# A change to a kernel

A Trainium2 kernel in raw Bass. Each change is traced through the code before it is run; then its result is given, and at the end why.

## The inputs

From the reference program:

~~~python
kernel_name = 'mk_conv_attn_hybrid_d2_conv_nchw128_1196d4'
~~~

The reference program's inputs, by name, type and shape:

~~~text
x: float32 [4, 128, 64, 64]
L0_conv_w_reduce: float32 [32, 128]
L0_conv_b_reduce: float32 [32]
L0_conv_w_span: float32 [392, 32]
L0_conv_b_span: float32 [392]
L1_attn_w_qkv: float32 [384, 128]
L1_attn_w_proj: float32 [128, 128]
L1_attn_b_proj: float32 [128]
L1_ffn_sigma: float32 [16]
L1_ffn_phi: float32 [4096, 16]
L1_ffn_M_u: float32 [4, 3, 128, 128]
L1_ffn_M_phi_plus: float32 [4, 16, 128, 128]
L1_ffn_M_phi_minus: float32 [4, 16, 128, 128]
L1_ffn_log_weights: float32 [4]
L1_ffn_gumbel: float32 [4]
~~~

## The kernel

This version passes the check below. Parts that the changes do not touch are left out, as marked.

~~~python
from contextlib import ExitStack
import concourse.bass as bass
from concourse import mybir
F32 = mybir.dt.float32
F16 = mybir.dt.float16
I32 = mybir.dt.int32
ALU = mybir.AluOpType
ACT = mybir.ActivationFunctionType
AX = mybir.AxisListType
P = 128
B = 4
IMG = 64
T = IMG * IMG
CH = 512
NCH = T // CH
ROWS = CH // IMG
KS = 7
DIL = 2
PAD = 6
GC = 8
CG = P // GC
# ... lines 22 to 30 stand in the diff
GN_CH = 4
GN_EPS = 1e-5
LN_EPS = 1e-5
HEADS = 4
HD = P // HEADS
WIN = 64
NW = CH // WIN
NPAIR = NW // 2
NEG = -10000.0
NK = 16
NE = 4
AR = 3
HALF = T // 2
NGRP = HALF // CH
DFT_N = 384
BINS = DFT_N // 2
DB = DFT_N // P
PIECES = HALF // P
SEG = 2 * P
SEGS_N = HALF // SEG
FILT_SCALE = 128.0
U_SCALE = 32.0
MAGIC = 1.5 * 2.0 ** 23
PI = 3.141592653589793
SIN = (-1.0 / 6, 1.0 / 120, -1.0 / 5040, 1.0 / 362880, -1.0 / 39916800)
VK = 3 * NK
PLANE = 16 * VK * 2
F_RI = 2 * PLANE
F_HL = 2 * F_RI
F_BIN = 2 * F_HL
PIECE = 2 * B * P
U_HL = PIECES * PIECE
U_RI = 2 * U_HL
U_BIN = 2 * U_RI
GROUPS = ((4, 4, 16, 4, 0), (2, 2, 8, 8, 1), (1, 1, 4, 16, 2), (0, 1, 2, 16, 3))
def program(nc, x, w_reduce, b_reduce, w_span, b_span, w_qkv, w_proj, b_proj,
# ... lines 67 to 74 left out
    top = ExitStack()
    with top:
        def sb(name, shape, dt=F32, on=top):
            return on.enter_context(nc.sbuf_tensor(name, shape, dt))
        def ps(name, shape, on):
            return on.enter_context(nc.psum_tensor(name, shape, F32))
        def sem(name):
            return top.enter_context(nc.semaphore(name))
        weights = sb("weights", [P, 8, P])
        ident = weights[:, 0]
        averager = weights[:, 1]
        gn_avg = weights[:, 2]
        eps_col = sb("eps_col", [P, 1])
        one_row = weights[0:1, 7]
# ... lines 89 to 94 left out
        X = sb("X", [P, B, T], on=stX)
        x_in = sem("x_in")
        st0 = ExitStack()
        with st0:
# ... lines 99 to 147 left out
            with nc.Block() as block:
                @block.sync
                def _(sp):
                    sp.dma_start(h_raw[1:P], bass.AP(phi.tensor, NK, [[2 * NK, P - 1], [SEG * NK, PIECES], [1, VK]])).then_inc(phi_ld, 16)
                    sp.dma_start(h_raw[0:1, 1:PIECES], bass.AP(phi.tensor, (SEG - 1) * NK, [[1, 1], [SEG * NK, PIECES - 1], [1, VK]])).then_inc(phi_ld, 16)
                    sp.dma_start(h_raw[0:1, 0:1, NK:VK], bass.AP(phi.tensor, 0, [[1, 1], [1, 1], [1, 2 * NK]])).then_inc(phi_ld, 16)
                    sp.dma_start(gate_in[:, 0], bass.AP(log_weights.tensor, 0, [[0, P], [1, NE]])).then_inc(gate_ld, 16)
# ... lines 155 to 174 left out
                def _(pool):
# ... lines 176 to 199 left out
                def _(pe):
                    pe.wait_ge(consts, 5)
                    pe.wait_ge(phi_rowmax, 1)
                    nc.tensor.transpose(psB[0:1, :], phi_m[:, 0:1], ident[:]).then_inc(phi_maxT, 1)
                    pe.wait_ge(phi_max, 1)
                    nc.tensor.matmul(psB[:, 0:1], one_row[:], phi_m[0:1, 1:2], start=True, stop=True).then_inc(phi_bc, 1)
# ... lines 206 to 208 left out
                    nc.tensor.transpose(psA[:, 3], wp_raw[:], ident[:]).then_inc(wT_ready, 1)
                    pe.wait_ge(wave_ready, 1)
                    for d in range(DB):
                        for half in range(2):
                            at = d * SEG + half * P
                            last = nc.tensor.transpose(psT[:, at // CH, at % CH:at % CH + P],
                                                       wave[:, 1 + half, d * P:(d + 1) * P], ident[:])
                    last.then_inc(wave_T, 1)
                    pe.wait_ge(phi_scaled, 1)
                    pe.wait_ge(h_zero, 2)
                    for n in range(8):
# ... lines 220 to 223 left out
                        for j in range(3):
                            first = j + s
                            last = nc.tensor.matmul(psF[0:BINS // 2, n % 4, 0:8 * VK],
                                                    wave[:, j, wh * BINS + ri:(wh + 1) * BINS:2],
                                                    h_n[:, first:first + 15:2], start=(j == 0), stop=(j == 2))
                        last.then_inc(filt_mm, 1)
                @block.scalar
                def _(act):
                    act.wait_ge(wave_T, 1)
                    flat = inv[:].rearrange("p d r -> p (d r)")
                    nc.scalar.activation(flat[:, 0:CH], psT[:, 0], ACT.Copy, scale=2.0 / DFT_N).then_inc(inv_ready, 1)
                    nc.scalar.activation(flat[:, CH:], psT[:, 1, 0:DB * SEG - CH], ACT.Copy, scale=2.0 / DFT_N).then_inc(inv_ready, 1)
                    for n in range(8):
                        wh, s, ri = n // 4, n // 2 % 2, n % 2
                        act.wait_ge(filt_mm, n + 1)
                        src = psF[0:BINS // 2, n % 4, 0:8 * VK]
                        span = slice((7 + s) * VK, (15 + s) * VK)
                        nc.scalar.activation(filt_v[:, wh, 0, 0, s, span, ri], src, ACT.Copy)
                        nc.scalar.activation(filt_v[:, wh, 0, 1, s, span, 1 - ri], src, ACT.Copy,
                                             scale=-1.0 if ri else 1.0).then_inc(filt_hi, 1)
# ... lines 244 to 250 left out
                def _(dve):
# ... lines 252 to 257 left out
                    def link(ins):
                        n[0] += 1
                        ins.then_inc(v0, 1)
                        dve.wait_ge(v0, n[0])
# ... lines 262 to 267 left out
                    nc.vector.tensor_reduce(phi_m[0:1, 1:2], psB[0:1, :], AX.X, ALU.max).then_inc(phi_max, 1)
                    dve.wait_ge(counted, 3)
                    chain(nc.vector.tensor_copy(idx32[:], idx[:]))
                    for j in range(3):
                        last = nc.vector.scalar_tensor_tensor(out=ang[:, j], in0=odd, scalar=lag[:, j:j + 1], in1=quarter,
# ... lines 273 to 277 left out
                    flat, sq = ang[:].rearrange("p j w -> p (j w)"), turns[:].rearrange("p j w -> p (j w)")
# ... lines 279 to 285 left out
                    nc.vector.scalar_tensor_tensor(out=poly, in0=poly, scalar=1.0, in1=flat, op0=ALU.add,
                                                   op1=ALU.mult).then_inc(wave_ready, 1)
# ... lines 288 to 290 left out
                    nc.vector.tensor_scalar(h_n[:, 2:], h_raw[:], phi_m[:, 3:4], FILT_SCALE, ALU.mult,
                                            ALU.mult).then_inc(phi_scaled, 1)
                    for n_ in range(8):
                        wh, s, ri = n_ // 4, n_ // 2 % 2, n_ % 2
                        dve.wait_ge(filt_hi, n_ + 1)
                        src = psF[0:BINS // 2, n_ % 4, 0:8 * VK]
                        span = slice((7 + s) * VK, (15 + s) * VK)
                        nc.vector.tensor_tensor(filt_v[:, wh, 1, 0, s, span, ri], src, filt_v[:, wh, 0, 0, s, span, ri],
                                                ALU.subtract)
                        nc.vector.scalar_tensor_tensor(out=filt_v[:, wh, 1, 1, s, span, 1 - ri], in0=src,
                                                       scalar=-1.0 if ri else 1.0,
                                                       in1=filt_v[:, wh, 0, 1, s, span, 1 - ri], op0=ALU.mult,
                                                       op1=ALU.subtract).then_inc(filt_lo, 1)
                    dve.wait_ge(gate_ld, 48)
                    link(nc.vector.tensor_tensor(gate_t[:, 0], gate_in[:, 0], gate_in[:, 1], ALU.add))
                    link(nc.vector.tensor_reduce(gate_s[:, 0:1], gate_t[:, 0], AX.X, ALU.max))
                    link(nc.vector.tensor_scalar(gate_t[:, 1], gate_t[:, 0], gate_s[:, 0:1], None, ALU.subtract))
                    link(nc.vector.memset(gate_s[:, 4:5], 1.0))
                    dve.wait_ge(expd, 1)
                    link(nc.vector.tensor_reduce(gate_s[:, 1:2], gate_t[:, 2], AX.X, ALU.add))
                    link(nc.vector.reciprocal(gate_s[:, 2:3], gate_s[:, 1:2]))
                    link(nc.vector.tensor_scalar(gate_t[:, 3], gate_t[:, 2], gate_s[:, 2:3], None, ALU.mult))
                    link(nc.vector.tensor_reduce(gate_s[:, 3:4], gate_t[:, 3], AX.X, ALU.max))
                    link(nc.vector.tensor_scalar(gate_t[:, 4], gate_t[:, 3], gate_s[:, 3:4], None, ALU.is_equal))
                    for i in range(NE):
                        link(nc.vector.tensor_tensor(gate_t[:, 5, i:i + 1], gate_t[:, 4, i:i + 1], gate_s[:, 4:5], ALU.mult))
                        link(nc.vector.tensor_tensor(gate_s[:, 4:5], gate_s[:, 4:5], gate_t[:, 5, i:i + 1], ALU.subtract))
                    link(nc.vector.tensor_tensor(gate_t[:, 6], gate_t[:, 5], gate_t[:, 3], ALU.subtract))
                    link(nc.vector.tensor_tensor(gate[:], gate_t[:, 6], gate_t[:, 3], ALU.add))
                    link(nc.vector.tensor_scalar(phi_m[:, 4:5], phi_m[:, 2:3], 1.0 / (FILT_SCALE * U_SCALE), None, ALU.mult))
                    dve.wait_ge(sigd, 2)
                    for i in range(NE):
                        link(nc.vector.tensor_scalar(mix[:, i], sig_in[:, 2], gate[:, i:i + 1], phi_m[:, 4:5],
                                                     ALU.mult, ALU.mult))
                    dve.wait_ge(wT_ready, 1)
                    nc.vector.tensor_copy(wqkvT[:], psA[:, 0:3])
# ... lines 327 to 355 stand in the diff
            ws_T = sem("ws_T")
            wr_ready = sem("wr_ready")
            span_rowmax = sem("span_rowmax")
            span_maxT = sem("span_maxT")
            span_max = sem("span_max")
# ... lines 361 to 388 stand in the diff
                    for n in range(3):
                        sp.dma_start(wr_raw[n * CR:(n + 1) * CR], w_reduce).then_inc(cw_in, 16)
                        sp.dma_start(bred[n * CR:(n + 1) * CR, 0:1], b_reduce.rearrange("(c a) -> c a", a=1)).then_inc(cw_in, 16)
                        sp.dma_start(ws_raw[:, :, n], w_span.rearrange("(t r) o -> r t o", r=98)).then_inc(cw_in, 16)
# ... lines 393 to 502 stand in the diff
                        ins.then_inc(v1, 1)
                        dve.wait_ge(v1, n[0])
                    dve.wait_ge(cw_in, 160)
                    link(nc.vector.tensor_reduce(rnorm[:, 0:1], wr_raw[:], AX.X, ALU.add, apply_absolute_value=True))
                    link(nc.vector.tensor_scalar(bred[:, 1:2], bred[:, 0:1], -1.0, None, ALU.mult))
                    link(nc.vector.tensor_tensor(rnorm[:, 1:2], bred[:, 0:1], bred[:, 1:2], ALU.max))
                    link(nc.vector.tensor_tensor(rnorm[:, 2:3], rnorm[:, 0:1], rnorm[:, 1:2], ALU.add))
                    link(nc.vector.tensor_scalar(rnorm[:, 2:3], rnorm[:, 2:3], 1e-30, None, ALU.max))
                    link(nc.vector.reciprocal(rnorm[:, 3:4], rnorm[:, 2:3]))
                    nc.vector.tensor_scalar(wr_n[:], wr_raw[:], rnorm[:, 3:4], RED_SCALE, ALU.mult, ALU.mult)
# ... lines 513 to 541 stand in the diff
                            last = nc.vector.bn_stats(bn[:, b, c], X[:, b, c * CH:(c + 1) * CH])
                    link(last)
                    for b in range(B):
                        last = nc.vector.bn_aggr(cstat[:, b], bn[:, b])
# ... lines 546 to 596 stand in the diff
        XN = sb("XN", [P, B, 2 + T], on=stN)
        mean_col = sb("mean_col", [P, NCH, NCH], on=stN)
        spread = sb("spread", [NCH, NCH, P], on=stN)
        mats_v = mats.rearrange("i p (k z) -> p i k z", k=NK)
        def layer_norm(name, matrices):
            st = ExitStack()
            with st:
                sq = shared[:, 0:2 * CH].rearrange("p (s c) -> p s c", s=2)
                var_sb = shared[0:NCH, 2 * CH:3 * CH]
                rstd = shared[0:NCH, 3 * CH:4 * CH]
                psM = ps(f"{name}_psM", [P, 3, CH], st)
                psV = ps(f"{name}_psV", [NCH, CH], st)
                psS = ps(f"{name}_psS", [P, 3, CH], st)
                mean_ready, centred, squared, summed = (sem(f"{name}_{s}") for s in ("mean", "centred", "squared", "summed"))
                rooted, inverted, spread_out, normed, pads = (sem(f"{name}_{s}") for s in ("rooted", "inverted", "spread", "normed", "pads"))
                if matrices:
                    m_raw = shared[:, 4 * CH:8 * CH].rearrange("p (s a i c) -> p s a i c", s=2, a=2, i=NE)
                    mt = shared[:, 8 * CH:12 * CH].rearrange("p (s i q c) -> p s i q c", s=2, i=NE, q=2)
                    raw_in = [sem("raw_in0"), sem("raw_in1")]
                    raw_used = sem("raw_used")
                    mt_step = sem("mt_step")
                    mats_out = [sem("mats_out0"), sem("mats_out1")]
                with nc.Block() as block:
                    if matrices:
                        @block.sync
                        def _(sp):
                            def load(k):
                                for sign, m in enumerate((m_plus, m_minus)):
                                    sp.dma_start(m_raw[:, k % 2, sign], bass.AP(m.tensor, k * (P * P), [[P, P], [NK * P * P, NE], [1, P]])).then_inc(raw_in[k % 2], 16)
# ... lines 626 to 639 left out
                    def _(pool):
# ... lines 641 to 649 left out
                        if matrices:
                            for k in range(NK):
# ... lines 652 to 655 left out
                                for q in range(2):
                                    nc.gpsimd.tensor_tensor(mt[:, s, :, q], m_raw[:, s, 0], m_raw[:, s, 1],
                                                            ALU.subtract if q else ALU.add).then_inc(raw_used, 1)
                                pool.wait_ge(raw_used, 2 * (k + 1))
                                for e in range(NE):
                                    nc.gpsimd.tensor_scalar(mt[:, s, e], mt[:, s, e], mix[:, e, k:k + 1], None,
                                                            ALU.mult).then_inc(mt_step, 1)
                                for e in range(1, NE):
                                    pool.wait_ge(mt_step, k * (2 * NE - 1) + NE + e - 1)
                                    nc.gpsimd.tensor_tensor(mt[:, s, e], mt[:, s, e], mt[:, s, e - 1],
                                                            ALU.add).then_inc(mt_step, 1)
                    @block.tensor
                    def _(pe):
                        pe.sem_inc(summed, 1)
                        pe.wait_ge(pads, 5)
                        pe.sem_inc(spread_out, 1)
                        with pe.Fori(0, B, 1) as b:
# ... lines 673 to 679 left out
                            def var(c):
# ... lines 681 to 683 left out
                                nc.tensor.matmul(psV[:], mean_col[:, c], sq[:, c % 2], start=(c == 0),
                                                 stop=(c == NCH - 1)).then_inc(summed, 1)
# ... lines 686 to 700 left out
                    def _(act):
                        act.sem_inc(rooted, 1)
                        with act.Fori(0, B, 1) as b:
                            for c in range(NCH):
                                act.wait_ge(centred, 1 + b * NCH + c + 1)
                                act.wait_ge(summed, 1 + b * NCH + max(c - 1, 0))
                                nc.scalar.activation(sq[:, c % 2], XN[:, b, 2 + c * CH:2 + (c + 1) * CH],
                                                     ACT.Square).then_inc(squared, 1)
                            act.wait_ge(summed, 1 + b * NCH + NCH)
                            act.wait_ge(inverted, 1 + b)
                            nc.scalar.activation(var_sb, psV[:], ACT.Sqrt, bias=eps_col[0:NCH]).then_inc(rooted, 1)
                    @block.vector
                    def _(dve):
                        dve.sem_inc(centred, 1)
                        dve.sem_inc(inverted, 1)
                        dve.sem_inc(normed, 1)
# ... lines 717 to 733 left out
        with st2:
# ... lines 735 to 751 left out
            at = carve(2, CH)
# ... lines 753 to 777 left out
            o_mm = sem("o_mm")
            o_out = sem("o_out")
# ... lines 780 to 782 left out
            with nc.Block() as block:
                @block.gpsimd
                def _(pool):
# ... lines 786 to 795 left out
                    def windows(c, s, b, at):
                        pool.wait_ge(v_mm, c + 1)
                        src = XN[:, b, bass.ds(2 + at * CH, CH)].rearrange("p (n a t) -> p n a t", a=1, t=WIN)
                        nc.gpsimd.tensor_copy(xs[:, s], src.to_broadcast([P, NW, 2, WIN])).then_inc(chunk_in, 1)
# ... lines 800 to 817 left out
                def _(pe):
# ... lines 819 to 825 left out
                    def scores(c, s):
# ... lines 827 to 829 left out
                        for n in range(NPAIR):
                            for w in range(2):
                                for h in range(HEADS):
                                    tok = slice((2 * n + w) * WIN, (2 * n + w + 1) * WIN)
                                    hp = slice(h * HD, (h + 1) * HD)
                                    col = (s * NPAIR + n) * WIN
                                    last = nc.tensor.matmul(psS[w * WIN:(w + 1) * WIN, h, col:col + WIN],
                                                            qs[hp, s, tok], ks[hp, s, tok], start=True, stop=True)
                        last.then_inc(s_mm, 1)
                    def values(c, s):
                        pe.wait_ge(pt_out, 2 + c)
                        for w in range(NW):
                            both = xs[:, s, w].rearrange("p a t -> p (a t)")
                            last = nc.tensor.matmul(psV[:, w // 4, (w % 4) * P:(w % 4 + 1) * P], both,
                                                    wqkvT[:, 2], start=True, stop=True)
                        last.then_inc(v_mm, 1)
                    def heads(c, s):
                        pe.wait_ge(probs, c + 1)
                        pe.wait_ge(v_out, c + 1)
                        for a in range(2):
                            for n in range(NPAIR):
                                last = nc.tensor.transpose(psV[:, a, n * P:(n + 1) * P],
# ... lines 852 to 854 left out
                        for n in range(NPAIR):
                            for w in range(2):
                                for a in range(2):
                                    hp = slice(a * 2 * HD, (a + 1) * 2 * HD)
                                    tok = slice((2 * n + w) * WIN, (2 * n + w + 1) * WIN)
                                    last = nc.tensor.matmul(psO[hp, 1, tok], vs[:, s, 2 * n + w, hp],
# ... lines 861 to 889 left out
                def _(act):
# ... lines 891 to 896 left out
                    def values_out(c, s):
                        act.wait_ge(v_mm, 2 + c + 1)
                        for j in range(2):
                            half = slice(j * WIN, (j + 1) * WIN)
                            dst = vs[half, s].rearrange("p w (a j c) -> p (w a) j c", a=2, j=2)[:, :, j]
                            src = psV[half].rearrange("p b (w a j c) -> p (b w a) j c", a=2, j=2, c=HD)[:, :, j]
                            last = nc.scalar.activation(dst, src, ACT.Copy)
# ... lines 904 to 931 left out
                def _(dve):
# ... lines 933 to 941 left out
                    def mask(c, s):
                        dve.wait_ge(s_mm, c + 1)
                        src = psS[:, :, s * NPAIR * WIN:(s + 1) * NPAIR * WIN].rearrange("p h (n k) -> p h n k", k=WIN)
# ... lines 945 to 962 left out
                    def add_projection(c, b, at_chunk):
                        dve.wait_ge(y_mm, c + 1)
                        xv = X[:, b, bass.ts(at_chunk, CH)]
# ... lines 966 to 996 left out
        with st3:
# ... lines 998 to 1019 left out
            with nc.Block() as block:
                @block.sync
                def _(sp):
# ... lines 1023 to 1029 left out
                    for f in range(STEPS):
                        p, d = f // DB, f % DB
                        at = d * (P // 2) * U_BIN + (1 - p % 2) * (U_HL // 2) + (PIECES // 2 - 1 - p // 2) * PIECE
# ... lines 1033 to 1039 left out
                def _(pe):
                    pe.wait_ge(mu_ready, NE)
                    for b in range(B):
                        for t in range(AG):
# ... lines 1044 to 1046 left out
                            for si, (c0, c1, ne) in enumerate(SEGS[A]):
                                for a in range(AR):
                                    lo = 2 + 2 * (A * CH + c0) + par - a
                                    last = nc.tensor.matmul(psA[:, t % 2, c0:c1], mu[:, ne - 1, a],
# ... lines 1051 to 1053 left out
                    def pieces(p):
                        if p:
                            pe.wait_ge(ut_out, p)
                        for z in range(2 * B):
                            lo = 2 + z // B + SEG * p
                            last = nc.tensor.transpose(psU[:, z], XN[:, z % B, lo:lo + SEG - 1:2], ident[:])
# ... lines 1060 to 1118 left out
        with st4:
            COLS = 2 * 2 * B * 16
            YH = NK * COLS
# ... lines 1122 to 1125 left out
            M = sb("M", [P, 2 * NK, P], on=st4)
# ... lines 1127 to 1139 left out
            t_mm = sem("t_mm")
            t_out = sem("t_out")
# ... lines 1142 to 1175 left out
            with nc.Block() as block:
                @block.sync
                def _(sp):
                    def load(g, i, s, first=False):
# ... lines 1180 to 1185 left out
                        U = area16[:, s * g.slot:s * g.slot + g.bins * PIECE].rearrange("p (w z) -> p w z", z=PIECE)
# ... lines 1187 to 1247 left out
                def _(pe):
                    pe.sem_inc(m_used, 8)
                    def conv(g, j, s, u):
# ... lines 1251 to 1255 left out
                        U = area16[0:g.rows, s * g.slot:s * g.slot + g.bins * PIECE].rearrange("p (w q b c) -> p w q b c", q=2, b=B, c=P)
# ... lines 1257 to 1413 left out
~~~

## The check

Each version is built for the chip and then run in the instruction-level simulator with its race detector on. The run must end, and the outputs must be finite and agree with the reference within bounds. A version can fail by a data race, a semaphore race, a deadlock, NaN or inf, wrong values, a read of memory that it has not written, or a refusal by the build. The simulator fills memory that was never written with NaN and refuses most reads of bytes that still belong to an earlier tile.

## Change 1, to the kernel above

~~~diff
--- before.py
+++ after.py
@@ -22,9 +22,9 @@
 CR = 32
 TAPS = KS * KS
 PW = IMG + 2 * PAD
-POOL_TAPS = 4
-PE_TAPS = KS - POOL_TAPS
-PROD_ROWS = 4
+GRID = PW // 2
+BLKS = 64
+WINP = 100
 KROWS = 3 * CR + 2
 RED_SCALE = 256.0
 SPAN_SCALE = 4096.0
@@ -327,29 +327,31 @@
                     link(nc.vector.tensor_copy(wprojT[:], psA[:, 3]))
         st1 = ExitStack()
         with st1:
-            xpad = sb("xpad", [P, PW, PW], on=st1)
-            red = sb("red", [KROWS, T], F16, on=st1)
-            tapw = sb("tapw", [KROWS, TAPS, P], F16, on=st1)
-            ws_raw = sb("ws_raw", [98, 4, 3, CR], on=st1)
-            ws32 = sb("ws32", [KROWS, GC * TAPS], on=st1)
-            ws_hi = sb("ws_hi", [KROWS, GC * TAPS], F16, on=st1)
-            ws16 = sb("ws16", [KROWS, GC * TAPS], F16, on=st1)
+            taps = sb("taps", [KROWS, GC, 16, WINP], F16, on=st1)
+            strip = sb("strip", [P, 2, 8, GRID, 10], on=st1)
+            red = sb("red", [KROWS, 2, 16 * BLKS], F16, on=st1)
+            wide = sb("wide", [P, 2 * BLKS * P], on=st1)
+            band = wide[0:WINP].rearrange("p (s k g a) -> p s k g a", s=2, k=BLKS, g=GC)
+            win = sb("win", [WINP, 2, 8, P], on=st1)
+            ws_raw = wide[0:98, 0:384].rearrange("p (t n o) -> p t n o", t=4, n=3)
+            ws32 = wide[0:KROWS, 384:384 + GC * TAPS]
+            ws_hi = wide[0:KROWS, 776:776 + GC * TAPS // 2].bitcast(F16)
+            ws16 = wide[0:KROWS, 972:972 + GC * TAPS // 2].bitcast(F16)
+            wr_raw = wide[0:3 * CR, 1168:1168 + P]
+            wr_n = wide[0:3 * CR, 1296:1296 + P]
+            bn = wide[:, 1424:1424 + B * NCH * 6].rearrange("p (b c x) -> p b c x", b=B, c=NCH)
             low_row = sb("low_row", [P, 1], on=st1)
-            span_m = sb("span_m", [P, 4], on=st1)
-            wr_raw = sb("wr_raw", [3 * CR, P], on=st1)
-            wr_n = sb("wr_n", [3 * CR, P], on=st1)
+            span_m = sb("span_m", [P, 6], on=st1)
+            halves = sb("halves", [P, 2], on=st1)
             wrT = sb("wrT", [P, 3 * CR], on=st1)
             bred = sb("bred", [3 * CR, 2], on=st1)
             bred_n = sb("bred_n", [3 * CR, 1], on=st1)
             rnorm = sb("rnorm", [3 * CR, 4], on=st1)
-            prod = sb("prod", [P, PROD_ROWS, POOL_TAPS, ROWS, IMG], on=st1)
-            sums = sb("sums", [P, POOL_TAPS, ROWS, IMG], on=st1)
-            direct = sb("direct", [P, KS, PE_TAPS, ROWS, IMG], on=st1)
-            bn = sb("bn", [P, B, NCH, 6], on=st1)
             cstat = sb("cstat", [P, B, 2], on=st1)
             dstat = sb("dstat", [P, 6, B], on=st1)
-            taps_ps = ps("taps_ps", [P, KS, CH], st1)
-            psI = ps("psI", [P, CH], st1)
+            psW = ps("psW1", [P, 2, 2 * CH], st1)
+            psM = ps("psM1", [P, 2, CH], st1)
+            psX = ps("psX1", [P, 2 * CH], st1)
             cw_in = sem("cw_in")
             wr_scaled = sem("wr_scaled")
             wr_T = sem("wr_T")
@@ -361,28 +363,30 @@
             span_bc = sem("span_bc")
             tap_ready = sem("tap_ready")
             low_rows = sem("low_rows")
+            half_rows = sem("half_rows")
             gn_a = sem("gn_a")
             gn_b = sem("gn_b")
             v1 = sem("v1")
             frame = sem("frame")
+            tap_zero = sem("tap_zero")
             gmean = sem("gmean")
             gvar = sem("gvar")
             gstd = sem("gstd")
             gnorm = sem("gnorm")
-            xpad_ready = sem("xpad_ready")
-            red_mm = sem("red_mm")
-            red_hi = sem("red_hi")
-            red_ready = sem("red_ready")
-            kern = sem("kern")
-            mul = sem("mul")
-            pool_added = sem("pool_added")
-            summed = sem("summed")
-            x_added = sem("x_added")
-            ADDS = KS - 1
-            SUMMED = KS * PE_TAPS + POOL_TAPS
-            EARLY = PE_TAPS * 5
-            LATE = SUMMED - EARLY
-            ADD_AT = 2 * PE_TAPS + 8
+            strip_ready = sem("strip_ready")
+            w_mm = sem("w_mm")
+            r_hi = sem("r_hi")
+            w_out = sem("w_out1")
+            t_mm = sem("t_mm1")
+            t_out = sem("t_out1")
+            o_mm = sem("o_mm1")
+            o_half = sem("o_half")
+            o_out = sem("o_out1")
+            UNITS = 4 * B
+            WS = 1 + GC
+            MADE = ((), (), (), (0, 1), (2, 3), (4, 5), (6,), (7,))
+            def shifted(b, d):
+                return 4 * b + d, b + d // 4, d % 4
             with nc.Block() as block:
                 @block.sync
                 def _(sp):
@@ -393,110 +397,155 @@
                     sp.dma_start(ws32[3 * CR:KROWS, :], bass.AP(b_span.tensor, 0, [[0, 2], [1, GC * TAPS]])).then_inc(cw_in, 16)
                 @block.gpsimd
                 def _(pool):
-                    nc.gpsimd.memset(xpad[:], 0.0).then_inc(frame, 1)
-                    pool.wait_ge(frame, 1)
-                    nc.gpsimd.memset(red[3 * CR:KROWS, :], RED_SCALE).then_inc(frame, 1)
-                    pool.wait_ge(frame, 2)
                     nc.gpsimd.memset(low_row[:], 0.0).then_inc(low_rows, 1)
                     pool.wait_ge(low_rows, 1)
                     nc.gpsimd.memset(low_row[CR:2 * CR], -1.0).then_inc(low_rows, 1)
                     pool.wait_ge(low_rows, 2)
                     nc.gpsimd.affine_select(out=low_row[:], in_=low_row[:], compare_op=ALU.not_equal, fill=-1.0,
                                             base=1 - KROWS, pattern=[[0, 1]], channel_multiplier=1).then_inc(low_rows, 1)
-                    pool.sem_inc(pool_added, ADDS)
-                    for b in range(B):
-                        with pool.Fori(0, NCH, 1) as c:
-                            g = b * NCH + c
-                            for i in range(1, KS):
-                                pool.wait_ge(mul, KS + (g * KS + i) * KS + POOL_TAPS)
-                                if i == 1:
-                                    pool.wait_ge(summed, (g + 1) * SUMMED)
-                                else:
-                                    pool.wait_ge(pool_added, (g + 1) * ADDS + i - 1)
-                                nc.gpsimd.tensor_tensor(sums[:], prod[:, 0] if i == 1 else sums[:], prod[:, i % PROD_ROWS],
-                                                        ALU.add).then_inc(pool_added, 1)
+                    nc.gpsimd.memset(taps[:], 0.0).then_inc(tap_zero, 1)
+                    nc.gpsimd.memset(strip[:], 0.0).then_inc(frame, 1)
+                    pool.wait_ge(frame, 1)
+                    nc.gpsimd.memset(red[3 * CR:KROWS], RED_SCALE).then_inc(frame, 1)
+                    pool.wait_ge(frame, 2)
+                    nc.gpsimd.memset(halves[:, 0:1], 0.0).then_inc(half_rows, 1)
+                    nc.gpsimd.memset(halves[:, 1:2], 1.0).then_inc(half_rows, 1)
+                    pool.wait_ge(half_rows, 2)
+                    for n in range(4):
+                        for g in range(2):
+                            nc.gpsimd.memset(halves[32 * n:32 * n + CG, g:g + 1], 1.0 - g).then_inc(half_rows, 1)
+                            pool.wait_ge(half_rows, 3 + 2 * n + g)
+                    pool.wait_ge(x_in, 16 * B)
+                    pool.wait_ge(gnorm, 1)
+                    for u in range(UNITS):
+                        b, hp, wp = u // 4, u // 2 % 2, u % 2
+                        if u >= 2:
+                            pool.wait_ge(t_mm, 8 * (u - 1))
+                        for first, n, col, cols in ((0, 1, 3, 7), (1, 6, 0, 10), (7, 1, 0, 7)):
+                            at = b * T + hp * IMG + wp + 2 * (4 * first - 3 + col)
+                            src = bass.AP(X, at, [[B * T, P], [8, n], [2 * IMG, 32], [2, cols]])
+                            nc.gpsimd.tensor_scalar(strip[:, u % 2, first:first + n, 3:35, col:col + cols], src, dstat[:, 2, b:b + 1],
+                                                    dstat[:, 4, b:b + 1], ALU.mult, ALU.add).then_inc(strip_ready, 1)
                 @block.tensor
                 def _(pe):
-                    pe.sem_inc(summed, SUMMED)
                     pe.wait_ge(cw_in, 160)
                     for t in range(4):
-                        last = nc.tensor.transpose(taps_ps[0:3 * CR, 0, t * 98:(t + 1) * 98],
+                        last = nc.tensor.transpose(psW[0:3 * CR, 0, t * 98:(t + 1) * 98],
                                                    ws_raw[:, t].rearrange("r n o -> r (n o)"), ident[0:98, 0:98])
                     last.then_inc(ws_T, 1)
                     pe.wait_ge(wr_scaled, 1)
-                    nc.tensor.transpose(psI[:, 0:3 * CR], wr_n[:], ident[0:3 * CR, 0:3 * CR]).then_inc(wr_T, 1)
+                    nc.tensor.transpose(psM[:, 0, 0:3 * CR], wr_n[:], ident[0:3 * CR, 0:3 * CR]).then_inc(wr_T, 1)
                     pe.wait_ge(span_rowmax, 1)
-                    nc.tensor.transpose(taps_ps[0:1, 3, 0:KROWS], span_m[0:KROWS, 0:1], ident[0:KROWS, 0:KROWS]).then_inc(span_maxT, 1)
+                    nc.tensor.transpose(psW[0:1, 1, 0:KROWS], span_m[0:KROWS, 0:1], ident[0:KROWS, 0:KROWS]).then_inc(span_maxT, 1)
                     pe.wait_ge(span_max, 1)
-                    nc.tensor.matmul(taps_ps[:, 4, 0:1], one_row[:], span_m[0:1, 1:2], start=True, stop=True).then_inc(span_bc, 1)
+                    nc.tensor.matmul(psM[:, 1, 0:1], one_row[:], span_m[0:1, 1:2], start=True, stop=True).then_inc(span_bc, 1)
                     pe.wait_ge(gn_a, 1)
-                    nc.tensor.matmul(taps_ps[:, 1, 0:B], gn_avg[:], dstat[:, 0], start=True, stop=True).then_inc(gmean, 1)
+                    nc.tensor.matmul(psW[:, 1, CH:CH + B], gn_avg[:], dstat[:, 0], start=True, stop=True).then_inc(gmean, 1)
                     pe.wait_ge(gn_b, 1)
-                    nc.tensor.matmul(taps_ps[:, 2, 0:B], gn_avg[:], dstat[:, 2], start=True, stop=True).then_inc(gvar, 1)
+                    nc.tensor.matmul(psW[:, 0, CH:CH + B], gn_avg[:], dstat[:, 2], start=True, stop=True).then_inc(gvar, 1)
                     pe.wait_ge(wr_ready, 1)
-                    pe.wait_ge(tap_ready, 1)
+                    pe.wait_ge(tap_ready, 16)
                     pe.wait_ge(gnorm, 1)
-                    def sum_up(g, m):
-                        if m < KS * PE_TAPS:
-                            i, j = m // PE_TAPS, m % PE_TAPS
-                            operand = direct[:, i, j]
-                            pe.wait_ge(mul, KS + (g * KS + i) * KS + POOL_TAPS + j + 1)
-                        else:
-                            operand = sums[:, m - KS * PE_TAPS]
-                            pe.wait_ge(pool_added, ADDS + (g + 1) * ADDS)
-                        if m == 0:
-                            pe.wait_ge(x_added, g + 1)
-                        nc.tensor.matmul(psI[:], ident[:], operand.rearrange("p r w -> p (r w)"), start=(m == 0),
-                                         stop=(m == SUMMED - 1), skip_group_check=True).then_inc(summed, 1)
-                    def chunk(b, c, after_another):
-                        g = b * NCH + c
-                        for t in range(TAPS):
-                            pe.wait_ge(mul, g * TAPS + t + 1)
-                            nc.tensor.matmul(taps_ps[:, t % KS], tapw[:, t], red[:, bass.ts(c, CH)],
-                                             start=True, stop=True, skip_group_check=True).then_inc(kern, 1)
-                            n = t // 2 if t % 2 else (SUMMED - 1 if t == TAPS - 1 else None)
-                            if n is None:
-                                continue
-                            if n >= LATE:
-                                sum_up(g, n - LATE)
-                            elif after_another:
-                                sum_up(g - 1, EARLY + n)
-                    for b in range(B):
-                        pe.wait_ge(xpad_ready, b + 1)
-                        for c in range(NCH):
-                            if c >= KS:
-                                pe.wait_ge(red_ready, b * NCH + c - KS + 1)
-                            nc.tensor.matmul(taps_ps[0:3 * CR, c % KS], wrT[:],
-                                             xpad[:, PAD + c * ROWS:PAD + (c + 1) * ROWS, PAD:PAD + IMG],
-                                             start=True, stop=True, skip_group_check=True).then_inc(red_mm, 1)
-                        pe.wait_ge(red_ready, (b + 1) * NCH)
-                        chunk(b, 0, b > 0)
-                        with pe.Fori(1, NCH, 1) as c:
-                            chunk(b, c, True)
-                    for n in range(LATE):
-                        sum_up(B * NCH - 1, EARLY + n)
+                    def reduce(b, d):
+                        u, _, cl = shifted(b, d)
+                        pe.wait_ge(strip_ready, 3 * u + 3)
+                        pe.wait_ge(w_out, 1 + WS * u)
+                        for m in range(4):
+                            src = bass.AP(strip, cl % 2 * (8 * GRID * 10) + (m + 3) * 10 + 3, [[16 * GRID * 10, P], [1, 4], [40, 8], [GRID * 10, 8]])
+                            last = nc.tensor.matmul(psW[0:3 * CR, cl % 2, m * 4 * BLKS:(m + 1) * 4 * BLKS], wrT[:], src,
+                                                    start=True, stop=True, skip_group_check=True)
+                        last.then_inc(w_mm, 1)
+                    def kernels(b, d, g):
+                        u, _, cl = shifted(b, d)
+                        n = WS * u + 1 + g
+                        pe.wait_ge(w_out, 2 + n if g == 0 else 1 + n)
+                        for at in range(16):
+                            last = nc.tensor.matmul(psW[0:WINP, (cl + 1 + g) % 2, at * BLKS:(at + 1) * BLKS], taps[:, g, at],
+                                                    red[:, cl % 2, at * BLKS:(at + 1) * BLKS], start=True, stop=True,
+                                                    skip_group_check=True)
+                        last.then_inc(w_mm, 1)
+                    def windows(b, d, r):
+                        u, _, cl = shifted(b, d)
+                        if r == 0:
+                            pe.wait_ge(strip_ready, 3 * u + 3)
+                        pe.wait_ge(t_out, 1 + 8 * u + r)
+                        flat = strip[:, cl % 2].rearrange("p n r c -> p n (r c)")
+                        for nb in range(8):
+                            last = nc.tensor.transpose(psX[0:WINP, nb * P:(nb + 1) * P], flat[:, nb, 40 * r:40 * r + WINP], ident[:])
+                        last.then_inc(t_mm, 1)
+                    def involve(b, d, r):
+                        u, _, cl = shifted(b, d)
+                        if r == 0:
+                            pe.wait_ge(w_out, 2 + WS * u + WS)
+                        pe.wait_ge(t_out, 1 + 8 * u + r + 1)
+                        if r % 2 == 0:
+                            pe.wait_ge(o_out, 1 + 4 * u + r // 2)
+                        bank = psM[:, r // 2 % 2].rearrange("p (g m x) -> p g m x", g=2, m=8)
+                        for nb in range(8):
+                            for ct in range(4):
+                                last = nc.tensor.matmul(bank[32 * ct:32 * ct + 32, :, r % 2 * 4:r % 2 * 4 + 4, nb * 4:nb * 4 + 4],
+                                                        win[:, r % 2, nb, 32 * ct:32 * ct + 32],
+                                                        band[:, cl % 2, r * 8 + nb, 2 * ct:2 * ct + 2],
+                                                        start=True, stop=True, skip_group_check=True)
+                        if r % 2:
+                            last.then_inc(o_mm, 1)
+                    def unit(b, cl, another):
+                        for r in range(8):
+                            if r < 7:
+                                windows(b, cl, r + 1)
+                            elif another:
+                                windows(b, cl + 1, 0)
+                            involve(b, cl, r)
+                            if another:
+                                if r == 1:
+                                    reduce(b, cl + 1)
+                                for g in MADE[r]:
+                                    kernels(b, cl + 1, g)
+                    reduce(0, 0)
+                    windows(0, 0, 0)
+                    for g in range(GC):
+                        kernels(0, 0, g)
+                    with pe.Fori(0, B - 1, 1) as b:
+                        for cl in range(4):
+                            unit(b, cl, True)
+                    for cl in range(4):
+                        unit(B - 1, cl, cl < 3)
                 @block.scalar
                 def _(act):
+                    act.sem_inc(t_out, 1)
                     act.wait_ge(gn_b, 2)
                     nc.scalar.activation(dstat[:, 3], dstat[:, 5], ACT.Sqrt, bias=eps_col[:]).then_inc(gstd, 1)
+                    act.wait_ge(wr_scaled, 1)
                     act.wait_ge(frame, 2)
-                    act.wait_ge(gnorm, 1)
-                    act.wait_ge(x_in, 16 * B)
-                    act.wait_ge(wr_scaled, 1)
-                    for b in range(B):
-                        if b:
-                            act.wait_ge(mul, KS + b * NCH * TAPS)
-                        nc.scalar.activation(xpad[:, PAD:PAD + IMG, PAD:PAD + IMG],
-                                             X[:, b].rearrange("p (h w) -> p h w", w=IMG), ACT.Identity,
-                                             bias=dstat[:, 4, b:b + 1], scale=dstat[:, 2, b:b + 1]).then_inc(xpad_ready, 1)
-                        for c in range(NCH):
-                            act.wait_ge(red_mm, b * NCH + c + 1)
-                            nc.scalar.activation(red[0:3 * CR, c * CH:(c + 1) * CH], taps_ps[0:3 * CR, c % KS], ACT.Identity,
-                                                 bias=bred_n[:]).then_inc(red_hi, 1)
+                    def reduced(b, d):
+                        u, _, cl = shifted(b, d)
+                        act.wait_ge(w_mm, WS * u + 1)
+                        nc.scalar.activation(red[0:3 * CR, cl % 2], psW[0:3 * CR, cl % 2], ACT.Identity,
+                                             bias=bred_n[:]).then_inc(r_hi, 1)
+                    def windows_out(b, d, r):
+                        u, _, cl = shifted(b, d)
+                        act.wait_ge(t_mm, 8 * u + r + 1)
+                        nc.scalar.activation(win[:, r % 2].rearrange("p n c -> p (n c)"), psX[0:WINP],
+                                             ACT.Copy).then_inc(t_out, 1)
+                    def unit(b, cl, another):
+                        for r in range(8):
+                            if r < 7:
+                                windows_out(b, cl, r + 1)
+                            elif another:
+                                windows_out(b, cl + 1, 0)
+                            if another and r == 1:
+                                reduced(b, cl + 1)
+                    reduced(0, 0)
+                    windows_out(0, 0, 0)
+                    with act.Fori(0, B - 1, 1) as b:
+                        for cl in range(4):
+                            unit(b, cl, True)
+                    for cl in range(4):
+                        unit(B - 1, cl, cl < 3)
                 @block.vector
                 def _(dve):
-                    dve.sem_inc(mul, KS)
-                    dve.sem_inc(x_added, 1)
+                    dve.sem_inc(w_out, 2)
+                    dve.sem_inc(o_out, 2)
                     n = [0]
                     def link(ins):
                         n[0] += 1
@@ -513,29 +562,31 @@
                     nc.vector.tensor_scalar(bred_n[:], bred[:, 0:1], rnorm[:, 3:4], RED_SCALE, ALU.mult,
                                             ALU.mult).then_inc(wr_scaled, 1)
                     dve.wait_ge(ws_T, 1)
-                    link(nc.vector.tensor_scalar(ws32[0:3 * CR, :], taps_ps[0:3 * CR, 0, 0:GC * TAPS], rnorm[:, 2:3], None,
+                    link(nc.vector.tensor_scalar(ws32[0:3 * CR, :], psW[0:3 * CR, 0, 0:GC * TAPS], rnorm[:, 2:3], None,
                                                  ALU.mult))
                     nc.vector.tensor_reduce(span_m[0:KROWS, 0:1], ws32[:], AX.X, ALU.max,
                                             apply_absolute_value=True).then_inc(span_rowmax, 1)
                     dve.wait_ge(wr_T, 1)
-                    nc.vector.tensor_copy(wrT[:], psI[:, 0:3 * CR]).then_inc(wr_ready, 1)
+                    nc.vector.tensor_copy(wrT[:], psM[:, 0, 0:3 * CR]).then_inc(wr_ready, 1)
                     dve.wait_ge(span_maxT, 1)
-                    nc.vector.tensor_reduce(span_m[0:1, 1:2], taps_ps[0:1, 3, 0:KROWS], AX.X, ALU.max).then_inc(span_max, 1)
+                    nc.vector.tensor_reduce(span_m[0:1, 1:2], psW[0:1, 1, 0:KROWS], AX.X, ALU.max).then_inc(span_max, 1)
                     dve.wait_ge(span_bc, 1)
-                    link(nc.vector.tensor_scalar(span_m[:, 2:3], taps_ps[:, 4, 0:1], 1e-30, None, ALU.max))
+                    link(nc.vector.tensor_scalar(span_m[:, 2:3], psM[:, 1, 0:1], 1e-30, None, ALU.max))
                     link(nc.vector.reciprocal(span_m[:, 3:4], span_m[:, 2:3]))
                     link(nc.vector.tensor_scalar(ws32[:], ws32[:], span_m[0:KROWS, 3:4], SPAN_SCALE, ALU.mult, ALU.mult))
-                    link(nc.vector.tensor_scalar(span_m[:, 2:3], span_m[:, 2:3], 1.0 / (RED_SCALE * SPAN_SCALE), None,
-                                                 ALU.mult))
+                    link(nc.vector.tensor_scalar(span_m[:, 2:3], span_m[:, 2:3], 1.0 / (RED_SCALE * SPAN_SCALE),
+                                                 None, ALU.mult))
+                    dve.wait_ge(half_rows, 10)
+                    link(nc.vector.tensor_scalar(span_m[:, 4:6], halves[:], span_m[:, 2:3], None, ALU.mult))
                     link(nc.vector.tensor_copy(ws_hi[:], ws32[:]))
                     dve.wait_ge(low_rows, 3)
                     link(nc.vector.scalar_tensor_tensor(out=ws16[:], in0=ws_hi[:], scalar=low_row[0:KROWS], in1=ws32[:],
                                                         op0=ALU.mult, op1=ALU.add))
-                    for k in range(TAPS):
-                        src = ws16[:].rearrange("p (g k) -> p g k", k=TAPS)[:, :, k:k + 1]
-                        last = nc.vector.tensor_copy(tapw[:, k].rearrange("p (g c) -> p g c", c=CG),
-                                                     src.to_broadcast([KROWS, GC, CG]))
-                    last.then_inc(tap_ready, 1)
+                    dve.wait_ge(tap_zero, 1)
+                    src = ws16[:].rearrange("p (g i j) -> p g i j", i=KS, j=KS)
+                    for at in range(16):
+                        dst = taps[:, :, at].rearrange("p g (i j) -> p g i j", j=10)[:, :, at // 4:at // 4 + KS, at % 4:at % 4 + KS]
+                        nc.vector.tensor_copy(dst, src).then_inc(tap_ready, 1)
                     dve.wait_ge(x_in, 16 * B)
                     for b in range(B):
                         for c in range(NCH):
@@ -546,51 +597,56 @@
                     link(last)
                     nc.vector.tensor_copy(dstat[:, 0], cstat[:, :, 0]).then_inc(gn_a, 1)
                     dve.wait_ge(gmean, 1)
-                    link(nc.vector.tensor_copy(dstat[:, 1], taps_ps[:, 1, 0:B]))
+                    link(nc.vector.tensor_copy(dstat[:, 1], psW[:, 1, CH:CH + B]))
                     link(nc.vector.tensor_tensor(dstat[:, 3], dstat[:, 0], dstat[:, 1], ALU.subtract))
                     link(nc.vector.tensor_tensor(dstat[:, 4], dstat[:, 3], dstat[:, 3], ALU.mult))
                     nc.vector.tensor_tensor(dstat[:, 2], dstat[:, 4], cstat[:, :, 1], ALU.add).then_inc(gn_b, 1)
                     dve.wait_ge(gvar, 1)
-                    nc.vector.tensor_copy(dstat[:, 5], taps_ps[:, 2, 0:B]).then_inc(gn_b, 1)
+                    nc.vector.tensor_copy(dstat[:, 5], psW[:, 0, CH:CH + B]).then_inc(gn_b, 1)
                     dve.wait_ge(gstd, 1)
                     link(nc.vector.reciprocal(dstat[:, 2], dstat[:, 3]))
                     nc.vector.scalar_tensor_tensor(out=dstat[:, 4], in0=dstat[:, 1], scalar=-1.0, in1=dstat[:, 2],
                                                    op0=ALU.mult, op1=ALU.mult).then_inc(gnorm, 1)
-                    def add_involution(g, b, c):
-                        dve.wait_ge(summed, (g + 2) * SUMMED)
-                        xv = X[:, b, bass.ts(c, CH)]
-                        nc.vector.scalar_tensor_tensor(out=xv, in0=psI[:], scalar=span_m[:, 2:3], in1=xv, op0=ALU.mult,
-                                                       op1=ALU.add).then_inc(x_added, 1)
-                    def chunk(b, c, before):
-                        g = b * NCH + c
-                        for i in range(KS):
-                            if i != 3:
-                                dve.wait_ge(pool_added, g * ADDS + i + PROD_ROWS if i < 3 else
-                                            (g + 1) * ADDS + max(i - PROD_ROWS, 1))
-                            for j in range(KS):
-                                t = i * KS + j
-                                if t == ADD_AT and before:
-                                    add_involution(*before)
-                                if j == POOL_TAPS:
-                                    dve.wait_ge(summed, g * SUMMED + (i + 1) * PE_TAPS)
-                                dve.wait_ge(kern, g * TAPS + t + 1)
-                                dst = prod[:, i % PROD_ROWS, j] if j < POOL_TAPS else direct[:, i, j - POOL_TAPS]
-                                at = (c * ROWS + i * DIL) * PW + j * DIL
-                                shifted = bass.AP(xpad, at, [[PW * PW, P], [PW, ROWS], [1, IMG]])
-                                nc.vector.tensor_tensor(dst, taps_ps[:, j].rearrange("p (r w) -> p r w", w=IMG), shifted,
-                                                        ALU.mult).then_inc(mul, 1)
-                    for b in range(B):
-                        for c in range(NCH):
-                            dve.wait_ge(red_hi, b * NCH + c + 1)
-                            low = red[2 * CR:3 * CR, c * CH:(c + 1) * CH]
-                            nc.vector.scalar_tensor_tensor(out=low, in0=taps_ps[2 * CR:3 * CR, c % KS],
-                                                           scalar=bred_n[2 * CR:3 * CR], in1=low, op0=ALU.add,
-                                                           op1=ALU.subtract).then_inc(red_ready, 1)
-                        dve.wait_ge(xpad_ready, b + 1)
-                        chunk(b, 0, (b * NCH - 1, b - 1, NCH - 1) if b else None)
-                        with dve.Fori(1, NCH, 1) as c:
-                            chunk(b, c, (b * NCH + c - 1, b, c - 1))
-                    add_involution(B * NCH - 1, B - 1, NCH - 1)
+                    def reduced_low(b, d):
+                        u, _, cl = shifted(b, d)
+                        dve.wait_ge(r_hi, u + 1)
+                        low = red[2 * CR:3 * CR, cl % 2]
+                        nc.vector.scalar_tensor_tensor(out=low, in0=psW[2 * CR:3 * CR, cl % 2],
+                                                       scalar=bred_n[2 * CR:3 * CR], in1=low, op0=ALU.add,
+                                                       op1=ALU.subtract).then_inc(w_out, 1)
+                    def kernels_out(b, d, g):
+                        u, _, cl = shifted(b, d)
+                        dve.wait_ge(w_mm, WS * u + 2 + g)
+                        src = psW[0:WINP, (cl + 1 + g) % 2].rearrange("p (a k) -> p k a", k=BLKS)
+                        nc.vector.tensor_copy(band[:, cl % 2, :, g], src).then_inc(w_out, 1)
+                    def add(b, cl, q):
+                        u = 4 * b + cl
+                        dve.wait_ge(o_mm, 4 * u + q + 1)
+                        at = b * T + (cl // 2 + 16 * q) * IMG + cl % 2
+                        xv = bass.AP(X, at, [[B * T, P], [2 * IMG, 8], [2, 32]])
+                        for g in range(2):
+                            if g:
+                                dve.wait_ge(o_half, 4 * u + q + 1)
+                            nc.vector.scalar_tensor_tensor(out=xv, in0=psM[:, q % 2, g * 256:(g + 1) * 256].rearrange("p (m x) -> p m x", m=8),
+                                                           scalar=span_m[:, 4 + g:5 + g], in1=xv, op0=ALU.mult,
+                                                           op1=ALU.add).then_inc(o_out if g else o_half, 1)
+                    def unit(b, cl, another):
+                        for r in range(8):
+                            if another:
+                                if r == 1:
+                                    reduced_low(b, cl + 1)
+                                for g in MADE[r]:
+                                    kernels_out(b, cl + 1, g)
+                            if r % 2:
+                                add(b, cl, r // 2)
+                    reduced_low(0, 0)
+                    for g in range(GC):
+                        kernels_out(0, 0, g)
+                    with dve.Fori(0, B - 1, 1) as b:
+                        for cl in range(4):
+                            unit(b, cl, True)
+                    for cl in range(4):
+                        unit(B - 1, cl, cl < 3)
         SHARED = B * T
         shared = sb("shared", [P, SHARED], on=stX)
         stN = ExitStack()
~~~

### Trace

1. The diff, hunk by hunk.
 - Constants: POOL_TAPS, PE_TAPS and PROD_ROWS go; GRID = 76 // 2 = 38, BLKS = 64, WINP = 100 arrive.
 - Buffers: `xpad`, `tapw`, `prod`, `sums`, `direct` go; `taps`, `strip`, `red` (two slots), `wide` (holding `band` and aliases `ws_raw`, `ws32`, `ws_hi`, `ws16`, `wr_raw`, `wr_n`, `bn`), `win` and `halves` arrive. PSUM: psW 4 banks, psM 2, psX 2.
 - Semaphores: `half_rows`, `tap_zero`, `strip_ready`, `w_mm`, `r_hi`, `w_out`, `t_mm`, `t_out`, `o_mm`, `o_half`, `o_out`.
 - Pool builds strips; PE does reduce, kernels, windows, involve; ACT evacuates reductions and windows; DVE evacuates kernels and adds into X.

2. Space per partition. `taps` 8·16·100·2 = 25600. `strip` 2·8·38·10·4 = 24320. `red` 2·1024·2 = 4096. `wide` 16384·4 = 65536. `win` 2·8·128·4 = 8192. These total 127744 bytes, with under 1 KiB of small tensors. X takes 65536, `weights` 4096; together about 198 KB of about 212,800. The old stage: xpad 23104, red 8192, tapw 12544, prod 4·4·512·4 = 32768, sums 8192, direct 7·3·512·4 = 43008, ws32/hi/16 3136, ws_raw 1536, wr 1024, bn 768: about 134 KB. The new stage is smaller. PSUM is 4+2+2 = 8 banks; the old was 7+1. Earlier stacks are closed, as `st0` ended.

3. Aliases in `wide`. ws_raw columns 0–383, ws32 384–775, ws_hi 776–971 (196 words = 392 fp16), ws16 972–1167, wr_raw 1168–1295, wr_n 1296–1423, bn 1424–1615 (4·8·6 = 192). They are disjoint. `band` per partition is 2·64·8·16 = 16384 words; slot 0 covers 0–8191 over partitions 0–99. Does the first band write (kernels_out(0,0,0), DVE) collide with outstanding readers? ws_raw was read by PE, ordered by `ws_T`. wr_n was read by the PE transpose, ordered by `wr_T`. ws16 is read by DVE for taps; `w_mm` >= 2 comes from PE after `tap_ready` 16, and PE matmuls increment `w_mm` afterwards, so that is closed. bn: cstat was linked. ws32's span reduction was followed by `span_maxT`. DMA writes ended with `cw_in` 160. Closed by the `dve.wait_ge(w_mm, ...)` line.

4. Setup PSUM. ws_T transpose in psW[...,0,0:392] (bank 0). span_maxT psW[0:1,1,0:98] (bank 2). gmean psW[:,1,512:516] (bank 3). gvar psW[:,0,512:516] (bank 1). wr_T psM bank 0, span_bc psM bank 1. The first reduce writes banks 0 and 1, after PE waits `wr_ready`, `tap_ready`, `gnorm`. DVE's read of bank 0 (ws32) precedes span_rowmax, which PE awaited. Each bank has a single setup result, and waits order its write, DVE's read and the bank's next write, so no conflict. The wait `half_rows` 10: two plus eight memsets = 10. `halves[32n:32n+16, g]` sets 1−g; the base is 0 in column 0, 1 in column 1. So rows 0–15 of each quadrant get (1,0), rows 16–31 (0,1): the mask that selects the even or odd group. The two initial memsets on Pool hit disjoint columns; `wait 2` covers them. Their increments share `half_rows` on the one engine, and no wait asks for 1. Memsets at partition 0,32,64,96 are legal starts.

5. Pool's other waits. `low_row` partition slice 32:64 is as before. `memset(taps)` is fp16 zero, incremented `tap_zero`. `strip` memset then `frame` 1. `red[96:98]` over two slots; RED_SCALE into rows 96,97; ws32 rows 96:98 carry b_span; row 97 low. `frame` 2 orders ACT. Does PE read red rows 96–97 ordered after that memset? PE waits w_out, which follows r_hi by ACT, which waited `frame` 2. Closed transitively. `strip` use of `gnorm` orders dstat.

6. Strip layout: strip[slot, n(8), 38, 10]: block column n covers padded columns 4n..4n+9 of a 38×38 sub-grid; the row interior is 3:35. For first=0: col 3..9, image columns 2·(0−3+3)=0 → subcolumns 0..6: at = base + 0, [8,1],[128,32],[2,7]. For n 1..6: col 0..9, at offset 2·(4−3)=2, step 8 per block; last block 6 reaches 24−3+9 = 30. For block 7: offset 2·(28−3) = 50, 7 columns 25..31. Column 7..9 stays zero. Correct. A four-dim AP with count 1 is allowed. The destination `strip[:, slot, first:first+n, 3:35, col:col+cols]` is partition + 3 dims. GpSimd tensor_scalar with scalar pointers in SBUF is legal. Strip is read at unit u on X; does an earlier DVE add alter X positions of another unit? Subgrid (hp,wp) of unit u: add writes only u's own positions (`cl//2`, `cl%2`). Pool's read of X unit u happens before strip_ready of u, hence before its add. Strided elements are disjoint between units in bytes. Closed, if race detection is byte exact; X is fp32 with interleaved 4-byte elements, so ranges overlap but bytes do not.

7. Strip slot reuse: unit u>=2 waits `t_mm` 8(u−1), all eight windows of u−2 done (cumulative 8(u−2)+8). But reduce(u−2) also reads strip slot. PE is in order: reduce(u−2) issues before windows(u−2, last), since reduce for cl+1 is at r==1 of the prior unit and its windows 1–7 come later. For u=0, reduce first. PE matmuls complete in program order per the Trainium skill's TensorE page. Closed. strip_ready waits: 3u+3, three increments a unit on Pool; order on the single engine. Pool increments of three writes: is wait 3u+3 met by exactly these? All increments come from Pool, and an instruction from unit u+1 might finish before one from u? Each count needs all previous in FIFO order; the same scheme stands in the constant chains of this program.

8. reduce: src AP offset slot·3040 + (m+3)·10+3, [6080,P],[1,4],[40,8],[380,8]. So dims (j column 4, row block step 4 rows, column block 8): a 256 column run, position order at=(m row phase, j), then rblock, nblock. Row = m+3+4·rb, column = 3+j: interior pixel (4rb+m, 4nb+j). Output index m·256 + j·64 + rb·8+nb: at = m·4+j, blk = rb·8+nb. Right, matching `red[..., at*64]` and `taps[:, g, at]` with shift at//4, at%4. Matmul output: 256 fp32, m=0,1 in one bank, 2,3 in the next: within banks. start=True on the second half clears only bits; the first half's data stays, as the Trainium skill's PSUM page says. Operands: wrT fp32 and strip fp32.

9. kernels: lhsT taps[:, g, at] [98, 100] fp16, rhs red [98, 64] fp16 → psW[0:100, slot, 64 columns]. taps[.., i·10+j window 10×10] with source pixel i+at//4, j+at%4: window pixel row index at//4+i in 0..9. Dilation 2 in image equals 1 in the subgrid; offset 3 = PAD/2. Windows transpose: flat[:, nb, 40r:40r+100] is rows 4r..4r+9, 10 columns: right. Window interior (4r+m) + i −3 +3. Correct.

10. psW slots. w_mm/w_out counts: per unit 9. Offsets: reduce sequence index 9u, kernels 9u+1+g. Slot of reduce is cl%2, of kernel g (cl+1+g)%2. Sequence 9u+k slot = (cl+k)%2; 9u parity = u parity = cl parity: alternating. Reduce waits w_out >= 1+9u: initial 2, so 9u−1 done: items through 9u−2, the same slot. Right. kernels n = 9u+1+g: waits 1+n, minus 2 gives n−1 items, so through n−2; g=0 waits 2+n, giving n done, thus including reduce low of this unit. Right. Does ACT's read of psW reduce slot finish first? DVE's reduced_low waits r_hi. Right.
 Deadlock: w_out ordering on DVE: reduced_low(b,cl+1) at r==1 then kernels. First reduce(0,0) wait w_out 1: initial 2 OK. Register-dependent b in the loop makes waits symbolic; `shifted(b, d)` for d=4 yields u = 4b+4, cl 0.

11. red slot reuse: ACT writes red[cl%2] for u at r==1 of u−1, after w_mm 9u+1. Readers are kernels(u−2), all on PE before reduce(u): done. low writes by DVE for u−2 earlier: ordered through PE. Closed. ACT writes rows 0..95; DVE rewrites 64..95 from psW rows 64–95: both inputs start at partition 64, same quadrant. DVE reads `low` (ACT's) and writes it: (ps + bias) − hi. Good.

12. band reuse: kernels_out(u, g) writes slot cl%2 while involve(u−1) reads the other. Involve(u−2) reads must be over: w_mm ≥ for kernels(u) on PE comes after all involves(u−2). Closed. Does involve see the band? r==0 waits w_out 2+9u+9: all. But PE at unit u's end: kernels g=6 at r=6, g=7 at r=7, then next unit windows(1), involve r=0 waits DVE kernels_out 7, issued by DVE at r=7 before add(q=3). DVE kernels(6) at r=6, (7) at r=7: PE's kernels(7) waits w_out 1+9u'+8, item 9u'+6 done, i.e. g=5. DVE at r=5 does kernels 5 then add(q=2) requiring o_mm after involve r=5, already issued on PE before kernels. PE r=5: involve 5 then kernels 5 (g=5). MADE[3]=(0,1), [4]=(2,3), [5]=(4,5). DVE order r=3: kernels_out 0,1, add 1. PE r=3: involve 3, kernels 0,1. kernels 0 waits reduced_low at DVE r=1, which precedes add(0). reduced_low needs r_hi, ACT at r==1 after windows_out(2); t_mm windows(2) was issued before involve(1). PE at r=1: windows 2, involve 1, reduce. No cycle. involve(4) waits o_out 1+4u+2 → initial 2 means 4u+1 adds: q=0 done, the same psM bank. For u=0,r=0: 1 ≤ 2. r=2 waits 4u+2, i.e. 4u adds done; right. DVE add(0) at r=1 needs o_mm after involve 1. No cycle: DVE reduced_low at r=1 blocks add 0, PE proceeds through reduce without add 0; involve 2 waits 4u+2 → adds 4u done, fine; involve 4 needs add 0, OK.

13. psX: windows r writes all of psX (2 banks) waiting t_out 1+8u+r: previous evacuation done. Involve(r) waits t_out 1+8u+r+1: win filled. unit: windows(r+1) issued before involve(r): needs t_out for r, fine. win slot reuse: ACT's windows_out(r+1) writes win[(r+1)%2], read by involve(r−1). ACT waits t_mm 8u+r+2 by windows(r+1), issued after involve(r−1). PE in order: closed. At another False, r=7: nothing. ACT's read spans two banks, 1024 columns fp32, allowed for reads.

14. involve matmul: lhsT win[0:100, slot, nb, 32ct..] fp32 [100,32]; rhs band[:, slot, blk, 2ct:2ct+2] shape [100,2,16] → 32 columns; output bank[32ct.., g 2, m rows 4, x 4] as [32,2,4,4]. Band is [s,k,g,a], a=16 → a = m·4+j. Output partitions 32ct at column tiles 0,32,64,96. K=100 row tile 0 spans all rows; no different row tiles. Bank = r//2%2 : psM[q%2]. Bank columns g·256 + m(8)·32 + x(32): 512. Row index r%2·4+.. is the subrow within q: subrows 8q..8q+7; image row 2·sub+hp = 16q+hp. add's `at` = (cl//2+16q)·64 + cl%2. Right, and xv is [P,8,32]. start=True repeated: each matmul stands alone; fine.
 Different column tiles write the same bank at the same time: the skill page permits it. ‖ DVE reads of psM: add(q) reads bank q%2 while PE writes the other bank; next use of that bank waits o_out. Closed.

15. add: g=0 then g=1 both update X in place, g=1 waits o_half 4u+q+1, only g=0 increments it. With halves, per partition one is zero times finite PSUM; the unused half holds other group's kernel on this channel: finite. span_m[:,4:6] linked before. Semaphore values: o_mm 64, t_mm 128, w_mm 144: small, and `o_out` has one increment source plus sem_inc. sem_inc(w_out,2) is by DVE itself at the start, before any of its instructions; t_out by ACT. PE waits are ordered with them on count. `act.wait_ge(frame, 2)` sits before reduced, fine.

16. Remaining: `bn_stats`, `dstat[:,5]` and gvar are unchanged apart from the bank. dstat[:,2], [:,4] readers move to Pool with `gnorm`; only the last write increments it, and reciprocal was linked. `tap_ready` counts 16 on DVE; dst AP taps[:, :, at] viewed [98, 8, 7, 7]: three free dims, within the 4-D layout. The semaphore names t_mm1, o_mm1 avoid later names. Inside `Fori`, `bass.AP(strip, ...)` offsets are static per cl; only waits, X address and dstat vary, and Pool's loop is unrolled. In `add`, at = b·4096 + const with symbolic b in a hand-built AP; the old code put a symbolic `at` into `bass.AP(xpad, at, ...)` likewise. b // 4-type expressions: `d // 4` is plain Python.
 The wait after the loop in `windows` with r==0 includes strip_ready: Pool for u+1 waits t_mm 8u, reached by the end of unit u−1. No cycle.

17. Forecast. Precision: fp32 window matmul and band fp32; hi/lo taps kept in fp16 triples. The riskiest new access is `band` overlaying the setup tensors, closed by `dve.wait_ge(w_mm, WS * u + 2 + g)` after PE's `tap_ready` wait; next the strip reuse closed by `pool.wait_ge(t_mm, 8 * (u - 1))`. No fault was met on the printed lines, so a pass is forecast, with residual risk in builder treatment of the new access patterns.

Verdict before the run: it passes the check (chance of passing: 77 in 100).

### Result

The version passed the check. It also gave the right result on a Trainium2 chip.

## Why change 1 passed

A near version was refused by the build:

~~~text
AssertionError: ran out of SBUF while allocating tensor wide (dt.float32[128, 16384]); need 65536B, have 64512B (base=164832, top=229344)
  line 1467, in kernel: program(nc, *args, out)
  line 333, in program: wide = sb("wide", [P, 2 * BLKS * P], on=st1)
  line 78, in sb: return on.enter_context(nc.sbuf_tensor(name, shape, dt))
~~~

From that version to this one (the hunks that bear on the fault; 4 others are left out):

~~~diff
--- before.py
+++ after.py
@@ -329,5 +329,5 @@
         with st1:
             taps = sb("taps", [KROWS, GC, 16, WINP], F16, on=st1)
-            strip = sb("strip", [P, 4, 8, GRID, 10], on=st1)
+            strip = sb("strip", [P, 2, 8, GRID, 10], on=st1)
             red = sb("red", [KROWS, 2, 16 * BLKS], F16, on=st1)
             wide = sb("wide", [P, 2 * BLKS * P], on=st1)
@@ -419,10 +420,10 @@
                     for u in range(UNITS):
                         b, hp, wp = u // 4, u // 2 % 2, u % 2
-                        if u >= 4:
-                            pool.wait_ge(t_mm, 8 * (u - 3))
+                        if u >= 2:
+                            pool.wait_ge(t_mm, 8 * (u - 1))
                         for first, n, col, cols in ((0, 1, 3, 7), (1, 6, 0, 10), (7, 1, 0, 7)):
                             at = b * T + hp * IMG + wp + 2 * (4 * first - 3 + col)
                             src = bass.AP(X, at, [[B * T, P], [8, n], [2 * IMG, 32], [2, cols]])
-                            nc.gpsimd.tensor_scalar(strip[:, u % 4, first:first + n, 3:35, col:col + cols], src, dstat[:, 2, b:b + 1],
+                            nc.gpsimd.tensor_scalar(strip[:, u % 2, first:first + n, 3:35, col:col + cols], src, dstat[:, 2, b:b + 1],
                                                     dstat[:, 4, b:b + 1], ALU.mult, ALU.add).then_inc(strip_ready, 1)
                 @block.tensor
@@ -451,5 +452,5 @@
                         pe.wait_ge(w_out, 1 + WS * u)
                         for m in range(4):
-                            src = bass.AP(strip, cl * (8 * GRID * 10) + (m + 3) * 10 + 3, [[32 * GRID * 10, P], [1, 4], [40, 8], [GRID * 10, 8]])
+                            src = bass.AP(strip, cl % 2 * (8 * GRID * 10) + (m + 3) * 10 + 3, [[16 * GRID * 10, P], [1, 4], [40, 8], [GRID * 10, 8]])
                             last = nc.tensor.matmul(psW[0:3 * CR, cl % 2, m * 4 * BLKS:(m + 1) * 4 * BLKS], wrT[:], src,
                                                     start=True, stop=True, skip_group_check=True)
@@ -469,5 +470,5 @@
                             pe.wait_ge(strip_ready, 3 * u + 3)
                         pe.wait_ge(t_out, 1 + 8 * u + r)
-                        flat = strip[:, cl].rearrange("p n r c -> p n (r c)")
+                        flat = strip[:, cl % 2].rearrange("p n r c -> p n (r c)")
                         for nb in range(8):
                             last = nc.tensor.transpose(psX[0:WINP, nb * P:(nb + 1) * P], flat[:, nb, 40 * r:40 * r + WINP], ident[:])
~~~

The change sits closest to the edge in SBUF. In the refused version, `taps`, a four-slot `strip` (4·8·38·10·4 = 48640 bytes) and `red` stood below `wide`. The message gives the rule: `wide` needs 65536 bytes, and 229344 − 164832 = 64512 remain, so it is 1024 short. The line that holds is `strip = sb("strip", [P, 2, 8, GRID, 10], on=st1)`. It frees 24320 bytes, putting the base at 140512 and the end of `wide` at 206048. `win` takes 8192 more and the columns after it about 600, so roughly 14 KB stay free.

Two slots are safe only with the lines that follow from them. `pool.wait_ge(t_mm, 8 * (u - 1))` holds unit u until all eight windows of unit u−2 have been transposed. `reduce` of u−2 is issued earlier on the same queue, and the TensorE page has matmuls complete in program order. The offset `cl % 2 * (8 * GRID * 10)`, the partition step `16 * GRID * 10` and `strip[:, cl % 2]` follow the new shape.

The new stage overlays setup tensors on `band`. The first `kernels_out` waits on `w_mm`, which PE raises that far only after `tap_ready` 16 and `gnorm`, when every aliased tensor has been read.

The trace in hindsight. The forecast was right. Step 2 decided the space: its 127744 bytes recount correctly, and the message bears out how much two `strip` slots matter. Step 7 closes their reuse. Step 12 leaves out one group: "PE r=5: involve 5 then kernels 5 (g=5)", and likewise "kernels 5" on DVE. `MADE[5]` is `(4, 5)`, so both engines handle g = 4 and g = 5 there; the absence of a cycle still holds. Step 7's remark that "the same scheme stands in the constant chains" is no argument, though one engine's `strip_ready` increments do reach 3u + 3 only after unit u. Step 16 wrongly lists `dstat` among what varies inside `Fori`: only Pool indexes it by `b`, in its unrolled loop. The pass settles step 17's doubt about the builder accepting the hand-built patterns. The chip run also gave the right result.

To carry over. When a change replaces stage buffers, add up the stage in bytes in allocation order, and for each buffer whose slot count is small check that the producer's wait covers, directly or through a later increment, the last reader as many units back as the buffer has slots.
